# A change to a kernel

A Trainium2 kernel in raw Bass. Each change is traced through the code before it is run; then its result is given, and at the end why.

## The inputs

From the reference program:

~~~python
kernel_name = 'mk_dlrm_tower_d1_rec_r8_e8f7d6'
~~~

The reference program's inputs, by name, type and shape:

~~~text
dense_ctx: float32 [2048, 16]
ids: int32 [2048, 26]
tbl_0: float32 [1250, 32]
tbl_1: float32 [125000, 32]
tbl_2: float32 [1000, 32]
tbl_3: float32 [1250, 32]
tbl_4: float32 [1250, 32]
tbl_5: float32 [12500, 32]
tbl_6: float32 [12500, 32]
tbl_7: float32 [1250, 32]
tbl_8: float32 [125000, 32]
tbl_9: float32 [1250, 32]
tbl_10: float32 [1000, 32]
tbl_11: float32 [1250, 32]
tbl_12: float32 [12500, 32]
tbl_13: float32 [125000, 32]
tbl_14: float32 [1250, 32]
tbl_15: float32 [12500, 32]
tbl_16: float32 [1250, 32]
tbl_17: float32 [1250, 32]
tbl_18: float32 [125000, 32]
tbl_19: float32 [125000, 32]
tbl_20: float32 [1250, 32]
tbl_21: float32 [12500, 32]
tbl_22: float32 [12500, 32]
tbl_23: float32 [1250, 32]
tbl_24: float32 [1250, 32]
tbl_25: float32 [1250, 32]
W_top1: float32 [272, 512]
b_top1: float32 [512]
W_top2: float32 [512, 256]
b_top2: float32 [256]
W_top3: float32 [256, 1]
L0_rec_W1: float32 [128, 26, 26]
L0_rec_b1: float32 [128]
L0_rec_W2: float32 [128, 128, 26]
L0_rec_b2: float32 [128]
~~~

## The kernel

This version passes the check below. Parts that the changes do not touch are left out, as marked.

~~~python
from contextlib import ExitStack
import concourse.bass as bass
from concourse import mybir
P = 128
BATCH, FIELDS, DIM = 2048, 26, 32
TILES = BATCH // P
QUADS = P // DIM
DENSE, HID1, HID2 = 16, 512, 256
M1, M2 = HID1 // P, HID2 // P
HOT = [20, 23, 24, 25, 2, 10]
ORDER = [f for f in range(FIELDS) if f not in HOT] + HOT
HOTS = len(HOT)
COLD = FIELDS - HOTS
HOT_P, HOT_CHUNKS = 125, 10
HOT_CHUNKS_OF = [10, 10, 10, 10, 8, 8]
# ... lines 16 to 21 stand in the diff
K0, L0, U0, V0 = 0, 4, 8, 9
GROUP_OF = [(K0, L0), (L0, U0), (U0, V0), (V0, HALF)]
BLOCK = 32
WITHIN = sum((b - a) * (b - a + 1) // 2 for a, b in GROUP_OF)
KL, KLU = (L0 - K0) * (U0 - L0), U0 - K0
KEPT = KL + KLU
ACROSS = HALF * (HALF + 1) // 2 - WITHIN
ONE_AT, X_AT = WITHIN, BLOCK
NONE_AT = BLOCK + ACROSS
E_AT = 3 * BLOCK
ROWS = [E_AT + HALF, E_AT]
BASE = [0, ROWS[0]]
PAIRS = ROWS[0] + ROWS[1]
COLS = FIELDS + 1
# ... lines 36 to 38 left out
OWN_SLOTS = 3
# ... lines 40 to 44 left out
N_PIECES = 2 * HALF + OWN_SLOTS
TERMS_W = [(b - a) * (HALF - (b - a)) for a, b in GROUP_OF]
TERMS_X = [(U0 - L0) * (HALF - U0) + HALF - V0, (L0 - K0) * (HALF - U0) + HALF - V0, KLU * (HALF - V0), 0]
TERMS = [w + x for w, x in zip(TERMS_W, TERMS_X)]
SPEC = [TERMS[0], TERMS[1], TERMS[2] + KEPT, TERMS[3] + KEPT]
AT_OWN = E_AT
AT_FH = AT_OWN + WITHIN
COMMON = AT_FH + HALF * HALF
WPACK = [[SPEC[g] + COMMON + SPEC[g + 1] for g in (0, 2)] for n in range(2)]
WPACK_AT = [[0, WPACK[0][0]], [sum(WPACK[0]), sum(WPACK[0]) + WPACK[1][0]]]
WPACK_ALL = sum(WPACK[0]) + sum(WPACK[1])
HR = DIM // 2
GR = 8
GROUPS = DIM // GR
GPH = GROUPS // 2
# ... lines 60 to 64 left out
RING = 5
YS = 4
CROSS = [(0, (L0, U0), (K0, L0)), (KL, (U0, V0), (K0, U0)), (KEPT, (V0, HALF), (K0, V0))]
def group(q):
    return [g for g, (a, b) in enumerate(GROUP_OF) if a <= q < b][0]
def bank_columns(n, g):
    return (SPEC[g], 0) if g % 2 == 0 else (0, COMMON)
# ... lines 72 to 80 left out
def wait(engine, sem, count):
    if count > 0:
        engine.wait_ge(sem, count)
def build(nc, ap, tables, out):
    f32, bf16, f16, i32 = mybir.dt.float32, mybir.dt.bfloat16, mybir.dt.float16, mybir.dt.int32
    ALU, ACT = mybir.AluOpType, mybir.ActivationFunctionType
    ctx = ExitStack()
    with ctx:
        def sb(name, shape, dt=f32):
            return ctx.enter_context(nc.sbuf_tensor(name, shape, dt))
        def pb(name, shape):
            return ctx.enter_context(nc.psum_tensor(name, shape, f32))
        def sem(name):
            return ctx.enter_context(nc.semaphore(name))
        idx_all = sb("idx_all", [P, TILES, FIELDS], i32)
        gathered = sb("gathered", [P, RING, FIELDS * DIM])
        et = [sb(f"et{p}", [P, DIM, COLS]) for p in range(2)]
        bd = [sb(f"bd{p}", [P, DIM, QUADS, COLS]) for p in range(2)]
        prod = [sb(f"prod{h}", [P, HR, PAIRS]) for h in range(2)]
        tt = [sb(f"tt{p}", [P, NSLOT, P]) for p in range(2)]
        cw = sb("cw", [P, N_PIECES, P])
        wz1 = sb("wz1", [P, 3, P])
        late = sb("late", [P, 2 * HID1 + M1 * HID2 + M1 * P + M2 * P + 2 * P + 2 * P])
        wt1 = late[:, 0:2 * HID1].rearrange("p (k m) -> p k m", k=2)
        at = 2 * HID1
# ... lines 106 to 114 left out
        y = sb("y", [1, YS, P])
        dense_t = sb("dense_t", [STACK_ROWS, BATCH], bf16)
        wt1d = sb("wt1d", [STACK_ROWS, HID1], bf16)
        small = sb("small", [P, M1 + 2 * M2 + 1])
        bt1, bt2 = small[:, 0:M1], small[:, M1:M1 + M2]
        wt3, b2c = small[:, M1 + M2:M1 + 2 * M2], small[:, M1 + 2 * M2:]
        b2k = sb("b2k", [P, 1])
        ident = sb("ident", [P, P])
        hot_table = sb("hot_table", [HOT_P, HOTS, HOT_CHUNKS, PARTS, DIM], bf16)
        one_hot = sb("one_hot", [P, HOT_CHUNKS, HOTS, P], bf16)
        row_i = sb("row_i", [HOT_P, HOT_CHUNKS], i32)
# ... lines 126 to 132 stand in the diff
        cb_own_blocks = cb_own[:, :, :, :].rearrange("p n (i s) c -> p s (n i) c", s=OWN_SLOTS)
        w2t = bd[1][:, :, :, :].rearrange("p r q s -> p (r q s)")[:, 0:P * FIELDS].rearrange("p (d h) -> p d h", h=P)
        wpack_all = gathered[:, 2:5, :].rearrange("p b f -> p (b f)")[:, 0:WPACK_ALL]
        wpack = [[wpack_all[:, WPACK_AT[n][i]:WPACK_AT[n][i] + WPACK[n][i]] for i in range(2)] for n in range(2)]
# ... lines 137 to 143 stand in the diff
        at += TILES * DENSE
        dense_part = [tt0_mem[:, at:at + TILES * DENSE].bitcast(bf16)[:, i * TILES * DENSE:(i + 1) * TILES * DENSE]
                      .rearrange("p (t f) -> p t f", f=DENSE) for i in range(2)]
# ... lines 147 to 153 stand in the diff
        fold_mem = tt[1][:, :, :].rearrange("p s b -> p (s b)")
        fold_half = fold_mem[:, 0:2 * H3].rearrange("p (n x y d) -> p n x y d", n=2, x=HALF, y=HALF)
        fold_kl = cw[:, :, :].rearrange("p s h -> p (s h)")[:, 0:2 * U0 * STRIPE].rearrange(
# ... lines 157 to 163 left out
        ids_d = nc.dram_tensor("hot_ids_16", (TILES, HOTS * P), f16, kind="Internal").ap()
        ps_t = [pb(f"ps_t{n}", [P, 1024]) for n in range(2)]
        ps_z = pb("ps_z", [P, 512])
        ps_1 = pb("ps_1", [P, 512])
        ps_e = pb("ps_e", [P, 512])
        ps_s = pb("ps_s", [P, 512])
        z1_ps, z2_ps = ps_z[:, 0:P], ps_z[:, P:2 * P]
        ps_2 = ps_1[:, 0:M2 * P]
        y_ps = ps_1[0:1, M2 * P:(M2 + 1) * P]
        e_ps = ps_e[:, 0:HR * COLS].rearrange("p (r s) -> p r s", s=COLS)
        last1_ps = [ps_t[m // 2][:, (m % 2) * 512:(m % 2) * 512 + P] for m in range(M1)]
# ... lines 175 to 194 stand in the diff
        s_fold = sem("s_fold")
        s_own_turned = sem("s_own_turned")
        s_cw_ps, s_cw_ev = sem("s_cw_ps"), sem("s_cw_ev")
        s_hot_parts = sem("s_hot_parts")
        s_wparts = sem("s_wparts")
        s_b2 = sem("s_b2")
        ids_ready = [sem(f"ids_ready{p}") for p in range(2)]
        gather_done = [[sem(f"gather_done{b}{n}") for n in range(2)] for b in range(RING)]
        et_done = sem("et_done")
        one_hot_ready = sem("one_hot_ready")
# ... lines 205 to 221 left out
        DENSE_TURNS = [range(t, t + 4) for t in range(0, TILES, 4)]
        pieces = [(cb_all[:, n, d, :], (S_0 + 1, S_1)[n] + d) for n in range(2) for d in range(HALF)]
        pieces += [(cb_own_turned[:, i * P:(i + 1) * P], S_OWN + i) for i in range(OWN_SLOTS)]
        CW_TURNS = [range(c, min(c + 4, N_PIECES)) for c in range(0, N_PIECES, 4)]
        LAST = TILES - 1
        def hot_count(t):
            return t - FIRST_HOT + 1
        def gathers_of(t, n):
# ... lines 230 to 235 stand in the diff
            sp.dma_start(idx_all[:, :, :], ap["idx"]).then_inc(s_idx, 16)
            sp.dma_start(ids_i[:, :], ap["hot_ids"]).then_inc(s_ids, 16)
            sp.dma_start(wpack_all, ap["wa"]).then_inc(s_pack, 16)
# ... lines 239 to 255 stand in the diff
                wait(sp, z_done, t - 1)
                places = [gx[p], tt[p][:, SLOT_ONE[1], :], tt[p][:, SLOT_ONE[0], :]]
                for i, place in enumerate(places):
                    row, end = GX_FIRST[i], GX_FIRST[i] + GX[i]
                    while row < end:
                        d, a = row // HALF, row % HALF
                        count, at = min(HALF - a, end - row), GX_AT[i] + row - GX_FIRST[i]
                        sp.dma_start(place[at:at + count, :],
                                     tt[p][E_AT + a:E_AT + a + count, S_E + d, :]).then_inc(gx_ready[p], 16)
                        row += count
# ... lines 266 to 281 stand in the diff
            for t in range(TILES - 3, TILES):
                store_y(t)
            for i in range(YS):
                sp.wait_ge(s_out[i], 16 * (TILES // YS))
        @block.gpsimd
        def _(pool):
# ... lines 288 to 291 left out
            nc.gpsimd.iota(row_i[:, :], pattern=[[HOT_P, HOT_CHUNKS]], base=0, channel_multiplier=1
                           ).then_inc(s_rows, 1)
            pool.wait_ge(s_idx, 16)
            for t in range(TILES):
# ... lines 296 to 301 stand in the diff
                        out=gathered[:, b, f * DIM:(f + 1) * DIM], out_offset=None, in_=tables[f],
                        in_offset=bass.IndirectOffsetOnAxis(ap=idx_all[:, t, f:f + 1], axis=0),
                    ).then_inc(gather_done[b][f // HALF], 16)
        @block.vector
        def _(dve):
            nc.vector.memset(dense_s, 0.0).then_inc(s_parts, 1)
            for p in range(2):
                last = nc.vector.memset(et[p][:, :, C_ONE:C_ONE + 1], 1.0)
# ... lines 310 to 315 stand in the diff
            for row, part, _ in STACK:
                if part == 0:
                    nc.vector.tensor_copy(dense_s[:, :, row:row + DENSE], dense_part[0])
            nc.vector.tensor_tensor(dense_n, dense_n, dense_part[0], ALU.subtract).then_inc(s_parts, 1)
# ... lines 320 to 322 left out
            for row, part, _ in STACK:
                if part == 1:
# ... lines 325 to 364 stand in the diff
                    if count:
                        o = cb_all[:, :, :, row:row + count]
                        if second:
                            term = fold_half[:, :, q, p0:q, :].rearrange("p n y d -> p n d y")
# ... lines 369 to 374 stand in the diff
                            "p d (y x) -> p d y x", x=p1 - p0)
                        if second:
                            term = fold_half[:, n, q0:q1, p0:p1, :].rearrange("p x y d -> p d x y")
                        else:
                            term = fold_half[:, n, p0:p1, q0:q1, :].rearrange("p x y d -> p d y x")
                        last = nc.vector.tensor_tensor(o, o, term, ALU.add)
                last.then_inc(s_fold, 1)
            def fold_kept(second):
                for q in range(HALF):
                    row, p0 = within_row(q)
                    g, count = group(q), q - p0 + 1 - second
# ... lines 386 to 389 left out
                    if second:
# ... lines 391 to 393 left out
                    for d0, d1, place in others(g):
                        o = cb_all[:, :, d0:d1, AT_OWN + row:AT_OWN + row + count]
                        nc.vector.tensor_tensor(o, o, term[:, :, place:place + d1 - d0, :], ALU.add)
                xs, ys = (GROUP_OF[1], GROUP_OF[0]) if second else (GROUP_OF[0], GROUP_OF[1])
                at = TERMS_W[int(second)]
                for n in range(2):
                    term = fold_own(*xs, at, at + (ys[1] - ys[0]) * (HALF - U0))[:, n, :, :].rearrange(
                        "p x (y d) -> p x y d", d=HALF - U0).rearrange(
                            "p x y d -> p d x y" if second else "p x y d -> p d y x")
                    o = cb_own[:, n, OWN_FIRST:, 0:KL].rearrange("p d (y x) -> p d y x", x=L0 - K0)
                    nc.vector.tensor_tensor(o, o, term, ALU.add)
                if second:
# ... lines 406 to 409 left out
                last = nc.vector.tensor_tensor(o, o, term, ALU.add)
                last.then_inc(s_fold, 1)
            def one_hots(t):
                dve.wait_ge(ids_ready[t % 2], 16 * (t // 2 + 1))
# ... lines 414 to 420 stand in the diff
                dve.wait_ge(rows_picked[i], hot_count(t))
                fields = ROUNDS[i]
                nf = len(fields)
                f0 = (COLD + fields[0]) * DIM
                nc.vector.tensor_reduce(gathered[:, t % RING, f0:f0 + nf * DIM].rearrange("p (f k) -> p f k", k=DIM),
                                        ps_s[:, 0:nf * PARTS * DIM].rearrange("s (f i d) -> s f d i", i=PARTS, d=DIM),
                                        axis=mybir.AxisListType.X, op=ALU.add).then_inc(rows_placed[i], 1)
            def transposed(t, n):
                p, b = t % 2, t % RING
                wait(dve, bd_ready, t - 1)
                if n == 1:
                    for i in range(2):
                        dve.wait_ge(rows_placed[i], hot_count(t))
                dve.wait_ge(gather_done[b][n], 16 * gathers_of(t, n))
                nc.vector.transpose(
                    et[p][:, :, AT_HALF[n]:AT_HALF[n] + HALF].rearrange("p r f -> p f r"),
# ... lines 437 to 443 stand in the diff
                dve.wait_ge(et_done, 2 * t + n + 1)
                if n == 0:
                    wait(dve, e_read, 2 * t + h)
                else:
                    wait(dve, prod_ready[1 - h], t + h)
                nc.vector.tensor_copy(e_ps[:, :, f0:f0 + HALF], e[:, :, f0:f0 + HALF]).then_inc(e_mirrored, 1)
                if n == 0:
                    wait(dve, t_done[1], GROUPS * (t - 1) + GPH * (h + 1))
                    nc.vector.tensor_copy(prod[h][:, :, E_AT:E_AT + HALF], e[:, :, 0:HALF])
                dve.wait_ge(e_mirrored, mirrored_by(t, h, n))
                def within(q):
                    row, p0 = within_row(q)
                    at, count = BASE[n] + row, q - p0 + 1
                    return nc.vector.tensor_tensor(
                        prod[h][:, :, at:at + count], e[:, :, f0 + p0:f0 + q + 1],
                        e_ps[:, :, f0 + q:f0 + q + 1].broadcast_to([P, HR, count]), ALU.mult)
                def across(row, q0, q1, p0, p1):
                    at, ny, nx = BASE[n] + X_AT + row, q1 - q0, p1 - p0
                    nc.vector.tensor_tensor(
                        prod[h][:, :, at:at + ny * nx].rearrange("p r (y x) -> p r y x", x=nx),
                        e[:, :, f0 + p0:f0 + p1].unsqueeze(2).broadcast_to([P, HR, ny, nx]),
                        e_ps[:, :, f0 + q0:f0 + q1].unsqueeze(3).broadcast_to([P, HR, ny, nx]), ALU.mult)
                for row, (q0, q1), (p0, p1) in CROSS:
                    across(row, q0, q1, p0, p1)
                for q in range(HALF):
                    last = within(q)
                if n == 0:
# ... lines 471 to 508 stand in the diff
                        transposed(s + 1, n)
                if s + 2 < TILES:
                    one_hots(s + 2)
                if s + 1 < TILES:
                    for n in range(2):
                        products(s + 1, 0, n)
# ... lines 515 to 528 stand in the diff
                     dense_bank[i][0:STACK_ROWS, 0:len(ts) * P]).then_inc(s_dn_ev, 1)
            act.wait_ge(s_own0, 1)
# ... lines 531 to 537 stand in the diff
                     bank[:, common + AT_FH:common + COMMON])
                if g >= 2:
                    kept = KL if g == 2 else KEPT
                    at = spec + TERMS[g]
# ... lines 542 to 558 stand in the diff
            def triples_out(t, g, n):
                p = t % 2
                if g == 0 and n == 0:
                    wait(act, z_done, t - 1)
                act.wait_ge(t_done[n], GROUPS * t + g + 1)
                samples = slice(g * GR, (g + 1) * GR)
                c, own = n * C_B, 2 * (1 - n) * BLOCK
                parts = [(0, E_AT, 0, (S_0, S_1)[n], (C_ONE, 0)[n], HALF + 1),
                         (0, BLOCK, E_AT, (S_1, S_0 + 1)[n], c, HALF),
                         (X_AT, BLOCK, own, S_OWN, c + U0 - OWN_FIRST, OWN_SLOTS),
                         (X_AT, BLOCK, own + BLOCK, S_OWN, c + U0 - OWN_FIRST + OWN_SLOTS, OWN_SLOTS)]
                if n == 0:
                    parts.append((E_AT, HALF, E_AT, S_E, C_B, HALF))
                for row, rows, at, s0, c0, count in parts:
                    last = copy(
                        tt[p][at:at + rows, s0:s0 + count, :].rearrange("p s (q r) -> p s q r", q=QUADS)[:, :, :, samples],
                        ps_t[n][row:row + rows, :].rearrange("p (r w) -> p r w", w=RW)[:, :, 0:QUADS * COLS].rearrange(
                            "p r (q s) -> p s q r", q=QUADS)[:, c0:c0 + count, :, :])
                last.then_inc(t_copied[n], 1)
            def z_out(t):
                act.wait_ge(z_done, t + 1)
                wait(act, top1_done, t)
                copy(z[:, 0, :], z1_ps)
                if t == 0:
                    act.wait_ge(s_b2, 1)
                nc.scalar.activation(z[:, 1, :], z2_ps, ACT.Identity, bias=b2k[:, 0:1]).then_inc(z_ready, 1)
            def h1_out(t):
                act.wait_ge(top1_done, t + 1)
                wait(act, top2_done, t)
                if t == 0:
                    act.wait_ge(s_wparts, 5)
                for m in range(M1):
                    last = nc.scalar.activation(h1[:, m, :], ps_1[:, m * P:(m + 1) * P], ACT.Relu,
                                                bias=bt1[:, m:m + 1])
                last.then_inc(h1_ready, 1)
            def h2_out(t):
                act.wait_ge(top2_done, t + 1)
                wait(act, y_done, t)
# ... lines 597 to 600 left out
            def y_out(t):
                act.wait_ge(y_done, t + 1)
                wait(act, s_out[t % YS], 16 * (t // YS))
                copy(y[:, t % YS, :], last_y_ps if t == LAST else y_ps).then_inc(y_ready, 1)
            for q in range(QUADS):
# ... lines 606 to 609 left out
            for q in range(QUADS):
                diagonal(1, q)
            for g in range(GPH):
# ... lines 613 to 617 left out
            for i, turn_pieces in enumerate(CW_TURNS):
                act.wait_ge(s_cw_ps, i + 1)
                bank = cw_bank[i % 2]
# ... lines 621 to 626 stand in the diff
                for n in range(2):
                    triples_out(1, g, n)
            for q in range(QUADS):
                diagonal(2, q)
            for s in range(2, TILES):
# ... lines 632 to 666 left out
        def _(pe):
            pe.wait_ge(s_ident, 1)
            pe.wait_ge(s_parts, 5)
            for i, ts in enumerate(DENSE_TURNS):
                for j, t in enumerate(ts):
# ... lines 672 to 690 stand in the diff
                    if h == 0:
                        pe.wait_ge(bd_ready, t + 1)
                    pe.wait_ge(prod_ready[h], t + 1)
                wait(pe, t_copied[n], GROUPS * t + g)
                for j in range(GR):
                    r = g * GR + j
                    last = nc.tensor.matmul(
                        ps_t[n][0:ROWS[n], j * RW:j * RW + QUADS * COLS],
                        prod[h][:, r - h * HR, BASE[n]:BASE[n] + ROWS[n]],
                        bd[p][:, r, :, :].rearrange("p q s -> p (q s)"), start=True, stop=True)
                last.then_inc(t_done[n], 1)
            def pick_rows(t, i):
                pe.wait_ge(one_hot_ready, hot_count(t))
                wait(pe, rows_placed[1 - i], hot_count(t) - (1 - i))
                for jj, j in enumerate(ROUNDS[i]):
                    chunks = HOT_CHUNKS_OF[j]
                    for c in range(chunks):
                        last = nc.tensor.matmul(ps_s[:, jj * PARTS * DIM:(jj + 1) * PARTS * DIM],
                                                one_hot[0:HOT_P, c, j, :],
                                                hot_table[:, j, c, :, :].rearrange("p i d -> p (i d)"),
                                                start=(c == 0), stop=(c == chunks - 1))
                last.then_inc(rows_picked[i], 1)
            def z2_part(t, lo, hi):
                p = t % 2
                if lo == 0:
                    for n in range(2):
                        pe.wait_ge(t_copied[n], GROUPS * (t + 1))
                    wait(pe, z_ready, t)
                for i in range(lo, hi):
                    nc.tensor.matmul(z2_ps, cw[:, i, :], tt[p][:, pieces[i][1], :],
                                     start=(i == 0), stop=(i == N_PIECES - 1))
            def z1_part(t):
                p = t % 2
                if t == 0:
                    pe.wait_ge(s_wz_added, 1)
                pe.wait_ge(gx_ready[p], MOVED * (t // 2 + 1))
                nc.tensor.matmul(z1_ps, wz1[:, 2, :], gx[p][:, :], start=True, stop=False)
                for n in range(2):
                    last = nc.tensor.matmul(z1_ps, wz1[0:Z1_ROWS[n], n, :], tt[p][0:Z1_ROWS[n], SLOT_ONE[n], :],
                                            start=False, stop=(n == 1))
                last.then_inc(z_done, 1)
            def top1(t):
                if t == 0:
                    pe.wait_ge(s_wparts, 5)
                    pe.wait_ge(s_top, 16 * 2)
                pe.wait_ge(z_ready, t + 1)
                wait(pe, y_ready, t)
                for m in range(M1):
                    cols = slice(m * P, (m + 1) * P)
                    nc.tensor.matmul(ps_1[:, cols], wt1d[:, cols], dense_t[:, t * P:(t + 1) * P],
                                     start=True, stop=False)
                    nc.tensor.matmul(ps_1[:, cols], wt1[:, 0, cols], z[:, 0, :], start=False, stop=False)
                    last = nc.tensor.matmul(ps_1[:, cols], wt1[:, 1, cols], z[:, 1, :], start=False, stop=True)
                last.then_inc(top1_done, 1)
            def top2(t):
                pe.wait_ge(h1_ready, t + 1)
                wait(pe, h2_ready, t)
                wait(pe, y_ready, t)
# ... lines 749 to 753 left out
            def top3(t):
                pe.wait_ge(h2_ready, t + 1)
# ... lines 756 to 769 stand in the diff
                for n in range(2):
                    triples(1, g, n)
            pe.wait_ge(s_fold, 4)
            for i, turn_pieces in enumerate(CW_TURNS):
                if turn_pieces[-1] >= 2 * HALF:
                    pe.wait_ge(s_own_turned, 1)
                wait(pe, s_cw_ev, i - 1)
                bank = cw_bank[i % 2]
                for j, c in enumerate(turn_pieces):
                    last = nc.tensor.transpose(bank[:, j * P:(j + 1) * P], pieces[c][0], ident[:, :])
                last.then_inc(s_cw_ps, 1)
# ... lines 781 to 793 stand in the diff
                triples(s, 0, 0)
                if hot:
                    pick_rows(s + 1, 0)
                triples(s, 0, 1)
                top1(s - 2)
                z2_part(s - 1, 0, 4)
                triples(s, 1, 0)
                if hot:
                    pick_rows(s + 1, 1)
                z2_part(s - 1, 4, 10)
                triples(s, 1, 1)
                z2_part(s - 1, 10, 15)
                triples(s, 2, 0)
                top2(s - 2)
                triples(s, 2, 1)
                z2_part(s - 1, 15, 22)
                top3(s - 2)
                triples(s, 3, 0)
                triples(s, 3, 1)
                z2_part(s - 1, 22, N_PIECES)
                z1_part(s - 1)
            z2_part(LAST, 0, 4)
            top1(LAST - 1)
            z2_part(LAST, 4, 14)
            top2(LAST - 1)
            z2_part(LAST, 14, 22)
            top3(LAST - 1)
            z2_part(LAST, 22, N_PIECES)
# ... lines 822 to 825 left out
            pe.wait_ge(z_ready, TILES)
# ... lines 827 to 841 left out
            for i in range(2):
                pe.wait_ge(rows_placed[i], hot_count(LAST))
# ... lines 844 to 849 left out
def packed_terms():
# ... lines 851 to 873 left out
    for n in range(2):
        own, other = (slice(m * HALF, (m + 1) * HALF) for m in (n, 1 - n))
        f0 = n * HALF
        def terms(w, at, ys, ds, width=None, place=0):
            (y0, y1), (d0, d1) = ys, ds
            width = width or d1 - d0
# ... lines 880 to 882 left out
        for g, (a, b) in enumerate(GROUP_OF):
# ... lines 884 to 892 left out
            if g >= 2:
                x = BASE[n] + X_AT
                w[at:at + KEPT] = w1z[x:x + KEPT]
        for i in range(2):
            w = packs[n][i][SPEC[2 * i]:SPEC[2 * i] + COMMON]
            w[AT_OWN:AT_FH] = w1z[BASE[n]:BASE[n] + WITHIN]
            w[AT_FH:COMMON] = w1q[own, other].reshape(-1)
            w[0:E_AT] = w1p[BASE[1 - n]:BASE[1 - n] + E_AT]
    return np.concatenate([packs[n][i] for n in range(2) for i in range(2)]), z_rows
def laid_out(inputs):
    import numpy as np
    order = np.array(ORDER)
    terms, z_rows = packed_terms()
    w1 = inputs["L0_rec_W1"][:, order][:, :, order]
    rest = [inputs["L0_rec_b1"][:, None], np.zeros((P, 1), np.float32)]
    once = np.concatenate([w1.reshape(P, FIELDS * FIELDS), *rest], axis=1)
    turned = np.concatenate([w1.transpose(0, 2, 1).reshape(P, FIELDS * FIELDS), *rest], axis=1)
    def second(codes):
        single = (codes >= ONE) | (codes % (FIELDS + 1) == 0)
        return np.where(single, ZERO, codes)
    ids = inputs["ids"].reshape(TILES, P, FIELDS)
    arrays = {
        "idx": ids[:, :, order].transpose(1, 0, 2),
        "hot_ids": ids[:, :, HOT].transpose(0, 2, 1).reshape(TILES, HOTS * P),
        "dense": inputs["dense_ctx"].reshape(TILES, P, DENSE).transpose(1, 0, 2),
        "wa": once[:, terms], "wb": turned[:, second(terms)],
        "za": once[:, z_rows].transpose(2, 1, 0), "zb": turned[:, second(z_rows)].transpose(2, 1, 0),
        "w2t": inputs["L0_rec_W2"][:, :, order].transpose(1, 2, 0),
# ... lines 921 to 931 stand in the diff
    arrays["wd"] = wd
    arrays["small"] = np.concatenate([inputs["b_top1"].reshape(M1, P).T, inputs["b_top2"].reshape(M2, P).T,
                                      inputs["W_top3"].reshape(M2, P).T, inputs["L0_rec_b2"][:, None]], axis=1)
    arrays.update({t: inputs[t] for t in TABLES})
    return {name: np.ascontiguousarray(a) for name, a in arrays.items()}
def kernel(**inputs):
    import numpy as np
# ... lines 939 to 942 left out
    arrays, ap = {}, {}
    for name, a in laid_out({k: np.asarray(v) for k, v in inputs.items()}).items():
        arrays[f"in_{name}"] = a
        ap[name] = nc.dram_tensor(f"in_{name}", a.shape, mybir.dt.from_np(a.dtype), kind="ExternalInput").ap()
    out = nc.dram_tensor("out", (BATCH, 1), mybir.dt.float32, kind="ExternalOutput").ap()
    build(nc, ap, [ap[t] for t in TABLES], out)
    result = run_bass_kernel_spmd(nc, [arrays], core_ids=[0])
    return result.results[0]["out"]
~~~

## The check

Each version is built for the chip and then run in the instruction-level simulator with its race detector on. The run must end, and the outputs must be finite and agree with the reference within bounds. A version can fail by a data race, a semaphore race, a deadlock, NaN or inf, wrong values, a read of memory that it has not written, or a refusal by the build. The simulator fills memory that was never written with NaN and refuses most reads of bytes that still belong to an earlier tile. The race detector takes semaphore waits and drains, with what follows from them, as order. Queue order serves between TensorE's matmuls and transposes, except in the row-tile case below; on another engine it does not order a compute instruction's write after an earlier compute instruction's read, whatever the distance. It also counts as data races, when nothing orders them, two engines on one PSUM bank and 32-partition quadrant, reads included; two matmuls from different row tiles of one tiling mode into one bank and quadrant; and two Pool instructions in which different Q7 cores both read or both write the same 16 partitions, the cores being counted from each operand's start partition. A wait on an engine's compute instruction covers its earlier compute instructions. Most reads of SBUF or PSUM bytes last written under another tensor's name are refused, padding included.

## Change 1, to the kernel above

~~~diff
--- before.py
+++ after.py
@@ -16,6 +16,7 @@
 ROUNDS = [range(0, 3), range(3, 6)]
 PARTS = 3
 FIRST_HOT = 0
+PICKS_AT = [17, 21]
 STACK = [(0, 0, 0), (DENSE, 1, 0), (2 * DENSE, 2, 0), (64, 0, 1), (64 + DENSE, 1, 1), (96, 0, 2)]
 STACK_ROWS = 96 + DENSE
 HALF = FIELDS // 2
@@ -126,7 +127,7 @@
         row_no = sb("row_no", [HOT_P, HOT_CHUNKS])
         ids_i = sb("ids_i", [TILES, HOTS * P], i32)
         ids_h = sb("ids_h", [TILES, HOTS * P], f16)
-        ids_b = [sb(f"ids_b{p}", [HOT_P, HOTS, P + 2], f16) for p in range(2)]
+        ids_b = [sb(f"ids_b{p}", [P, HOTS, P + 2], f16) for p in range(2)]
         cb_own = sb("cb_own", [P, 2, OWN_BLOCKS, BLOCK])
         uv_mem = sb("uv_mem", [P, 2 * (HALF - U0) * max(TERMS[2:])])
         cb_all = late[:, 0:2 * HALF * P].rearrange("p (n d c) -> p n d c", n=2, d=HALF)
@@ -137,7 +138,7 @@
         tt0_mem = tt[0][:, :, :].rearrange("p s b -> p (s b)")
         wpack_t = tt0_mem[:, 0:WPACK_ALL]
         HOT_F = HOTS * HOT_CHUNKS * DIM
-        hot_n = tt0_mem[0:HOT_P, WPACK_ALL:WPACK_ALL + HOT_F].rearrange("p (j c d) -> p j c d", j=HOTS, d=DIM)
+        hot_n = tt0_mem[:, WPACK_ALL:WPACK_ALL + HOT_F].rearrange("p (j c d) -> p j c d", j=HOTS, d=DIM)
         at = WPACK_ALL + HOT_F
         dense_flat = tt0_mem[:, at:at + TILES * DENSE]
         dense_n = dense_flat.rearrange("p (t f) -> p t f", f=DENSE)
@@ -147,7 +148,7 @@
         at += TILES * DENSE
         wz1_t = tt0_mem[:, at:at + 3 * P].rearrange("p (i h) -> p i h", h=P)
         assert at + 3 * P <= NSLOT * P
-        wd = prod[0][:, :, :].rearrange("p r c -> p (r c)")[0:STACK_ROWS, 0:HID1]
+        wd = gathered[:, 2:5, :].rearrange("p b f -> p (b f)")[0:STACK_ROWS, WPACK_ALL:WPACK_ALL + HID1]
         dense_s = prod[1][:, :, :].rearrange("p r c -> p (r c)")[:, 0:TILES * STACK_ROWS].rearrange(
             "p (t f) -> p t f", f=STACK_ROWS)
         H3, STRIPE, STRIPE_UV = HALF ** 3, max(TERMS), max(TERMS[2:])
@@ -175,20 +176,20 @@
         last2_ps = [ps_1[:, 0:P], ps_e[:, 0:P]]
         last_y_ps = ps_s[0:1, 0:P]
         dense_bank = [ps_z, ps_1, ps_e, ps_s]
-        base_bank = [ps_z[:, :], ps_1[:, :], ps_e[:, :], ps_s[:, :], ps_t[0][:, 0:512], ps_t[0][:, 512:],
-                     ps_t[1][:, 0:512], ps_t[1][:, 512:]]
+        base_bank = [ps_z[:, :], ps_1[:, :], ps_t[0][:, 0:512], ps_t[0][:, 512:], ps_t[1][:, 0:512], ps_t[1][:, 512:]]
         cw_bank = [ps_z, ps_1]
         s_idx, s_pack, s_w2, s_dense = sem("s_idx"), sem("s_pack"), [sem("s_w2a"), sem("s_w2b")], sem("s_dense")
         s_wz, s_hot, s_ids, s_wd, s_top = sem("s_wz"), sem("s_hot"), sem("s_ids"), sem("s_wd"), sem("s_top")
         s_small = sem("s_small")
         s_ident0, s_ident, s_rows = sem("s_ident0"), sem("s_ident"), sem("s_rows")
         s_parts = sem("s_parts")
-        s_ids_d = sem("s_ids_d")
+        s_ids_16, s_ids_d = sem("s_ids_16"), sem("s_ids_d")
+        s_row_no = sem("s_row_no")
         s_packed = sem("s_packed")
         s_wz_added = sem("s_wz_added")
         s_ones = sem("s_ones")
         s_prodc = sem("s_prodc")
-        s_zero = sem("s_zero")
+        s_zero = [sem(f"s_zero{p}") for p in range(2)]
         s_own0 = sem("s_own0")
         s_dn_ps, s_dn_ev = sem("s_dn_ps"), sem("s_dn_ev")
         s_base_ps, s_base_ev = sem("s_base_ps"), sem("s_base_ev")
@@ -230,6 +231,11 @@
             whole = HALF if n == 0 else HALF
             cold = HALF if n == 0 else HALF - HOTS
             return sum(whole if u < FIRST_HOT else cold for u in range(t % RING, t + 1, RING))
+        def spread_ids(queue, t):
+            wait(queue, one_hot_ready, hot_count(t - 2))
+            queue.dma_start(ids_b[t % 2][:, :, 0:P], ids_d[t:t + 1, :].rearrange("a (j s) -> a j s", s=P)
+                            .partition_broadcast(P).rearrange("p a j s -> p (a j) s")
+                            ).then_inc(ids_ready[t % 2], 16)
         block = ctx.enter_context(nc.Block())
         @block.sync
         def _(sp):
@@ -239,17 +245,12 @@
             sp.dma_start(wpack_t, ap["wb"]).then_inc(s_pack, 16)
             w2_half = [slice(i * HALF, (i + 1) * HALF) for i in range(2)]
             sp.dma_start(w2t[:, w2_half[0], :], ap["w2t"][:, w2_half[0], :]).then_inc(s_w2[0], 16)
-            sp.dma_start(wd, ap["wd"]).then_inc(s_wd, 16)
             sp.dma_start(hot_n, ap["hot"]).then_inc(s_hot, 16)
             sp.dma_start(w2t[:, w2_half[1], :], ap["w2t"][:, w2_half[1], :]).then_inc(s_w2[1], 16)
+            sp.dma_start(wd, ap["wd"]).then_inc(s_wd, 16)
             sp.dma_start(wz1[:, :, :], ap["za"]).then_inc(s_wz, 16)
             sp.dma_start(wz1_t, ap["zb"]).then_inc(s_wz, 16)
             sp.dma_start(small[:, :], ap["small"]).then_inc(s_small, 16)
-            def spread_ids(t):
-                wait(sp, one_hot_ready, hot_count(t - 2))
-                sp.dma_start(ids_b[t % 2][:, :, 0:P], ids_d[t:t + 1, :].rearrange("a (j s) -> a j s", s=P)
-                             .partition_broadcast(HOT_P).rearrange("p a j s -> p (a j) s")
-                             ).then_inc(ids_ready[t % 2], 16)
             def move_gx(t):
                 p, k = t % 2, t // 2
                 sp.wait_ge(t_copied[0], GROUPS * (t + 1))
@@ -266,16 +267,14 @@
             def store_y(t):
                 sp.wait_ge(y_ready, t + 1)
                 sp.dma_start(out[t * P:(t + 1) * P, :].rearrange("b a -> a b"), y[:, t % YS, :]).then_inc(s_out[t % YS], 16)
-            sp.wait_ge(s_hot_parts, 1)
-            sp.dma_start(ids_d, ids_h[:, :]).then_inc(s_ids_d, 16)
             sp.wait_ge(s_ids_d, 16)
-            spread_ids(0)
-            spread_ids(1)
-            spread_ids(2)
+            spread_ids(sp, 2)
+            sp.wait_ge(s_base_ps, FIELDS)
+            sp.dma_start(bd[1][:, :, :, :].rearrange("p r q s -> p (r q s)"), ap["zeros"]).then_inc(s_zero[1], 16)
             sp.wait_ge(s_cw_ps, len(CW_TURNS))
             for t in range(TILES):
                 if t + 3 < TILES:
-                    spread_ids(t + 3)
+                    spread_ids(sp, t + 3)
                 move_gx(t)
                 if t >= 3:
                     store_y(t - 3)
@@ -296,6 +295,7 @@
                 b = t % RING
                 if t == 2:
                     pool.wait_ge(s_base_ps, FIELDS)
+                    pool.wait_ge(s_wparts, 5)
                 wait(pool, et_done, 2 * (t - RING + 1))
                 for f in range(FIELDS if t < FIRST_HOT else COLD):
                     pool.indirect_dma_start(
@@ -310,6 +310,10 @@
             last.then_inc(s_ones, 1)
             nc.vector.memset(cb_all[:, :, :, AT_OWN + WITHIN:], 0.0)
             nc.vector.memset(cb_own[:, :, :, :], 0.0).then_inc(s_own0, 1)
+            dve.wait_ge(s_ids, 16)
+            nc.vector.tensor_copy(ids_h[:, :], ids_i[:, :]).then_inc(s_ids_16, 1)
+            dve.wait_ge(s_rows, 1)
+            nc.vector.tensor_copy(row_no[:, :], row_i[:, :]).then_inc(s_row_no, 1)
             dve.wait_ge(s_dense, 16)
             nc.vector.tensor_copy(dense_part[0], dense_n).then_inc(s_parts, 1)
             dve.wait_ge(s_parts, 2)
@@ -325,40 +329,19 @@
                     nc.vector.tensor_copy(dense_s[:, :, row:row + DENSE], dense_part[1])
             nc.vector.tensor_tensor(dense_s[:, :, 2 * DENSE:3 * DENSE], dense_n, dense_part[1], ALU.subtract
                                     ).then_inc(s_parts, 1)
-            dve.wait_ge(s_ids, 16)
-            nc.vector.tensor_copy(ids_h[:, :], ids_i[:, :]).then_inc(s_hot_parts, 1)
-            dve.wait_ge(s_rows, 1)
-            nc.vector.tensor_copy(row_no[:, :], row_i[:, :]).then_inc(s_hot_parts, 1)
             dve.wait_ge(s_pack, 32)
             nc.vector.tensor_tensor(wpack_all, wpack_all, wpack_t, ALU.add).then_inc(s_packed, 1)
-            lower, last_part = slice(64, STACK_ROWS), slice(96, STACK_ROWS)
-            dve.wait_ge(s_wd, 16)
-            nc.vector.tensor_copy(wt1d[0:64, :], wd[0:64])
-            for i, (rows, left) in enumerate(((lower, lower), (lower, last_part))):
-                nc.vector.tensor_copy(wt1d[rows, :], wd[rows]).then_inc(s_wparts, 1)
-                dve.wait_ge(s_wparts, 2 * i + 1)
-                nc.vector.tensor_tensor(wd[left], wd[left], wt1d[left, :], ALU.subtract).then_inc(s_wparts, 1)
-                dve.wait_ge(s_wparts, 2 * i + 2)
-            nc.vector.tensor_copy(wt1d[last_part, :], wd[last_part]).then_inc(s_wparts, 1)
-            dve.wait_ge(s_hot, 16)
-            for i in range(PARTS):
-                nc.vector.tensor_copy(hot_table[:, :, :, i, :], hot_n).then_inc(s_hot_parts, 1)
-                dve.wait_ge(s_hot_parts, 2 * i + 3)
-                if i < PARTS - 1:
-                    nc.vector.tensor_tensor(hot_n, hot_n, hot_table[:, :, :, i, :], ALU.subtract).then_inc(s_hot_parts, 1)
-                    dve.wait_ge(s_hot_parts, 2 * i + 4)
-            HOT_PARTS_DONE = 2 + 2 * PARTS - 1
-            dve.wait_ge(s_wz, 32)
-            nc.vector.tensor_tensor(wz1[:, :, :], wz1[:, :, :], wz1_t, ALU.add).then_inc(s_wz_added, 1)
-            dve.wait_ge(s_dn_ps, len(DENSE_TURNS))
-            dve.wait_ge(s_wparts, 5)
-            for h in range(2):
-                for n in range(2):
-                    at, none = BASE[n] + ONE_AT, BASE[n] + NONE_AT
-                    nc.vector.memset(prod[h][:, :, none:none + E_AT - NONE_AT], 0.0)
-                    last = nc.vector.memset(prod[h][:, :, at:at + 1], 1.0)
-            last.then_inc(s_prodc, 1)
-            def fold(second):
+            def dense_weights():
+                lower, last_part = slice(64, STACK_ROWS), slice(96, STACK_ROWS)
+                dve.wait_ge(s_wd, 16)
+                nc.vector.tensor_copy(wt1d[0:64, :], wd[0:64])
+                for i, (rows, left) in enumerate(((lower, lower), (lower, last_part))):
+                    nc.vector.tensor_copy(wt1d[rows, :], wd[rows]).then_inc(s_wparts, 1)
+                    dve.wait_ge(s_wparts, 2 * i + 1)
+                    nc.vector.tensor_tensor(wd[left], wd[left], wt1d[left, :], ALU.subtract).then_inc(s_wparts, 1)
+                    dve.wait_ge(s_wparts, 2 * i + 2)
+                nc.vector.tensor_copy(wt1d[last_part, :], wd[last_part]).then_inc(s_wparts, 1)
+            def fold_within(second):
                 for q in range(HALF):
                     row, p0 = within_row(q)
                     count = q - p0 + 1 - second
@@ -369,6 +352,7 @@
                         else:
                             term = fold_half[:, :, p0:q + 1, q, :].rearrange("p n x d -> p n d x")
                         nc.vector.tensor_tensor(o, o, term, ALU.add)
+            def fold_across(second):
                 for row, (q0, q1), (p0, p1) in CROSS:
                     for n in range(2):
                         o = cb_all[:, n, :, X_AT + row:X_AT + row + (q1 - q0) * (p1 - p0)].rearrange(
@@ -414,7 +398,7 @@
                 for i in range(2):
                     wait(dve, rows_picked[i], hot_count(t - 1))
                 for c in range(HOT_CHUNKS):
-                    last = nc.vector.tensor_scalar(one_hot[0:HOT_P, c, :, :], ids_b[t % 2][:, :, 0:P],
+                    last = nc.vector.tensor_scalar(one_hot[0:HOT_P, c, :, :], ids_b[t % 2][0:HOT_P, :, 0:P],
                                                    row_no[:, c:c + 1], None, ALU.is_equal)
                 last.then_inc(one_hot_ready, 1)
             def place_rows(t, i):
@@ -437,7 +421,7 @@
                     gathered[:, b, n * HALF * DIM:(n + 1) * HALF * DIM].rearrange("p (f k) -> p f k", k=DIM)
                 ).then_inc(et_done, 1)
             def mirrored_by(t, h, n):
-                return t * 4 + (n * 2 + h if t == 0 else h * 2 + n) + 1
+                return 4 * t + 2 * h + n + 1
             def products(t, h, n):
                 e = et[t % 2][:, h * HR:(h + 1) * HR, :]
                 f0 = AT_HALF[n]
@@ -471,38 +455,69 @@
                     last.then_inc(e_read, 1)
                 if n == 1:
                     last.then_inc(prod_ready[h], 1)
+            dve.wait_ge(s_dn_ps, len(DENSE_TURNS))
+            for h in range(2):
+                for n in range(2):
+                    at, none = BASE[n] + ONE_AT, BASE[n] + NONE_AT
+                    nc.vector.memset(prod[h][:, :, none:none + E_AT - NONE_AT], 0.0)
+                    last = nc.vector.memset(prod[h][:, :, at:at + 1], 1.0)
+            last.then_inc(s_prodc, 1)
+            dve.wait_ge(s_row_no, 1)
             one_hots(0)
+            dve.wait_ge(s_hot, 16)
+            hot_rows = hot_n[0:HOT_P]
+            for i in range(PARTS):
+                nc.vector.tensor_copy(hot_table[:, :, :, i, :], hot_rows).then_inc(s_hot_parts, 1)
+                dve.wait_ge(s_hot_parts, 2 * i + 1)
+                if i < PARTS - 1:
+                    nc.vector.tensor_tensor(hot_rows, hot_rows, hot_table[:, :, :, i, :], ALU.subtract
+                                            ).then_inc(s_hot_parts, 1)
+                    dve.wait_ge(s_hot_parts, 2 * i + 2)
             transposed(0, 0)
             dve.wait_ge(s_prodc, 1)
             dve.wait_ge(s_ones, 1)
-            dve.wait_ge(s_base_ev, FIELDS)
+            dve.wait_ge(s_dn_ev, len(DENSE_TURNS))
+            products(0, 0, 0)
             place_rows(0, 0)
-            products(0, 0, 0)
+            dense_weights()
             place_rows(0, 1)
-            products(0, 1, 0)
             transposed(0, 1)
-            for h in range(2):
-                products(0, h, 1)
+            products(0, 0, 1)
+            for n in range(2):
+                products(0, 1, n)
             one_hots(1)
             dve.wait_ge(s_own0, 1)
-            fold(0)
+            dve.wait_ge(s_base_ev, FIELDS)
+            fold_within(0)
             place_rows(1, 0)
+            fold_across(0)
+            place_rows(1, 1)
+            transposed(1, 0)
+            products(1, 0, 0)
+            transposed(1, 1)
+            products(1, 0, 1)
             dve.wait_ge(s_fold, 1)
-            fold(1)
-            transposed(1, 0)
-            place_rows(1, 1)
-            transposed(1, 1)
-            for n in range(2):
-                products(1, 0, n)
+            fold_within(1)
+            fold_across(1)
             dve.wait_ge(s_fold, 2)
             fold_kept(0)
             dve.wait_ge(s_fold, 3)
             fold_kept(1)
-            for s in range(1, TILES):
+            dve.wait_ge(s_wz, 32)
+            nc.vector.tensor_tensor(wz1[:, :, :], wz1[:, :, :], wz1_t, ALU.add).then_inc(s_wz_added, 1)
+            for n in range(2):
+                products(1, 1, n)
+            one_hots(2)
+            transposed(2, 0)
+            products(2, 0, 0)
+            for n in range(2):
+                place_rows(2, n)
+            transposed(2, 1)
+            products(2, 0, 1)
+            one_hots(3)
+            for s in range(2, TILES):
                 for n in range(2):
                     products(s, 1, n)
-                if s == 1:
-                    one_hots(2)
                 if s + 1 < TILES:
                     for n in range(2):
                         place_rows(s + 1, n)
@@ -515,14 +530,19 @@
         @block.scalar
         def _(act):
             act.dma_start(dense_n, ap["dense"]).then_inc(s_dense, 16)
+            act.wait_ge(s_ids_16, 1)
+            act.dma_start(ids_d, ids_h[:, :]).then_inc(s_ids_d, 16)
             def copy(dst, src):
                 return nc.scalar.activation(dst, src, ACT.Copy)
-            def zero(p):
-                return nc.scalar.activation(bd[p][:, :, :, :].rearrange("p r q s -> p r (q s)"),
+            def zero():
+                return nc.scalar.activation(bd[0][:, :, :, :].rearrange("p r q s -> p r (q s)"),
                                             ident[:, 0:QUADS * COLS].unsqueeze(1).broadcast_to([P, DIM, QUADS * COLS]),
                                             ACT.Copy, scale=0.0)
             act.wait_ge(s_ident, 1)
-            zero(0).then_inc(s_zero, 1)
+            zero().then_inc(s_zero[0], 1)
+            act.wait_ge(s_ids_d, 16)
+            for t in range(2):
+                spread_ids(act, t)
             for i, ts in enumerate(DENSE_TURNS):
                 act.wait_ge(s_dn_ps, i + 1)
                 copy(dense_t[:, ts[0] * P:(ts[-1] + 1) * P],
@@ -531,7 +551,7 @@
             for x in range(FIELDS):
                 n, q = x // HALF, x % HALF
                 g = group(q)
-                bank, (common, spec) = base_bank[x % 8], bank_columns(n, g)
+                bank, (common, spec) = base_bank[x % len(base_bank)], bank_columns(n, g)
                 act.wait_ge(s_base_ps, x + 1)
                 copy(cb_all[:, 1 - n, q, 0:AT_FH], bank[:, common:common + AT_FH])
                 copy(fold_half[:, n, q, :, :].rearrange("p y d -> p (y d)"),
@@ -542,17 +562,14 @@
                     copy(cb_own[:, 1 - n, OWN_FIRST + q - U0, 0:kept], bank[:, at:at + kept])
                 copy(fold_own(q, q + 1, 0, TERMS[g])[:, 1 - n, :, :].rearrange("p x c -> p (x c)"),
                      bank[:, spec:spec + TERMS[g]]).then_inc(s_base_ev, 1)
-            act.wait_ge(s_base_ps, FIELDS)
-            zero(1).then_inc(s_zero, 1)
-            act.wait_ge(s_small, 16)
-            nc.scalar.mul(b2k[:, :], b2c, float(DIM)).then_inc(s_b2, 1)
             def diagonal(t, q):
                 p = t % 2
                 rows = slice(q * DIM, (q + 1) * DIM)
                 if q == 0:
                     wait(act, t_done[1], GROUPS * (t - 1))
                     act.wait_ge(et_done, 2 * t + 2)
-                    act.wait_ge(s_zero, min(t + 1, 2))
+                    if t < 2:
+                        act.wait_ge(s_zero[p], (1, 16)[p])
                 last = copy(bd[p][rows, :, q, :], et[p][rows, :, :])
                 if q == QUADS - 1:
                     last.then_inc(bd_ready, 1)
@@ -621,6 +638,8 @@
                 last = copy(cw[:, turn_pieces[0]:turn_pieces[-1] + 1, :].rearrange("p s h -> p (s h)"),
                             bank[:, 0:len(turn_pieces) * P])
                 last.then_inc(s_cw_ev, 1)
+            act.wait_ge(s_small, 16)
+            nc.scalar.mul(b2k[:, :], b2c, float(DIM)).then_inc(s_b2, 1)
             act.dma_start(wt1[:, :, :], ap["wt1"]).then_inc(s_top, 16)
             act.dma_start(wt2[:, :, :], ap["wt2"]).then_inc(s_top, 16)
             for g in range(GPH, GROUPS):
@@ -672,19 +691,6 @@
                     last = nc.tensor.transpose(dense_bank[i][0:STACK_ROWS, j * P:(j + 1) * P], dense_s[:, t, :],
                                                ident[:, :])
                 last.then_inc(s_dn_ps, 1)
-            pe.wait_ge(s_packed, 1)
-            for x in range(FIELDS):
-                n, g = x // HALF, group(x % HALF)
-                if x % HALF == 0:
-                    pe.wait_ge(s_w2[n], 16)
-                if x < 4:
-                    pe.wait_ge(s_dn_ev, x + 1)
-                wait(pe, s_base_ev, x - 7)
-                width = SPEC[g] + COMMON
-                at = 0 if g % 2 == 0 else SPEC[g - 1]
-                nc.tensor.matmul(base_bank[x % 8][:, 0:width], w2t[:, x, :], wpack[n][g // 2][:, at:at + width],
-                                 start=True, stop=True).then_inc(s_base_ps, 1)
-            pe.wait_ge(s_base_ev, FIELDS)
             def triples(t, g, n):
                 p, h = t % 2, g // GPH
                 if g % GPH == 0 and n == 0:
@@ -756,14 +762,27 @@
                 for c in range(M2):
                     last = nc.tensor.matmul(y_ps, wt3[:, c:c + 1], h2[:, c, :], start=(c == 0), stop=(c == M2 - 1))
                 last.then_inc(y_done, 1)
-            pe.wait_ge(s_hot_parts, 7)
-            for i in range(2):
-                pick_rows(0, i)
+            pe.wait_ge(s_packed, 1)
+            pe.wait_ge(s_dn_ev, len(DENSE_TURNS))
+            for x in range(FIELDS):
+                n, g = x // HALF, group(x % HALF)
+                if x % HALF == 0:
+                    pe.wait_ge(s_w2[n], 16)
+                wait(pe, s_base_ev, x + 1 - len(base_bank))
+                width = SPEC[g] + COMMON
+                at = 0 if g % 2 == 0 else SPEC[g - 1]
+                nc.tensor.matmul(base_bank[x % len(base_bank)][:, 0:width], w2t[:, x, :],
+                                 wpack[n][g // 2][:, at:at + width], start=True, stop=True).then_inc(s_base_ps, 1)
+                if x == PICKS_AT[0]:
+                    pe.wait_ge(s_hot_parts, 5)
+                if x in PICKS_AT:
+                    pick_rows(0, PICKS_AT.index(x))
+            pe.wait_ge(s_base_ev, FIELDS)
             pe.wait_ge(s_prodc, 1)
             for g in range(GROUPS):
                 for n in range(2):
                     triples(0, g, n)
-                if g == 2:
+                if g == 1:
                     pick_rows(1, 0)
             pick_rows(1, 1)
             for g in range(GPH):
@@ -781,13 +800,12 @@
             triples(1, GPH, 0)
             triples(1, GPH, 1)
             pick_rows(2, 0)
+            triples(1, GPH + 1, 0)
             pe.wait_ge(s_cw_ev, len(CW_TURNS))
             z2_part(0, 0, 10)
-            triples(1, GPH + 1, 0)
+            triples(1, GPH + 1, 1)
             pick_rows(2, 1)
-            z2_part(0, 10, 20)
-            triples(1, GPH + 1, 1)
-            z2_part(0, 20, N_PIECES)
+            z2_part(0, 10, N_PIECES)
             z1_part(0)
             for s in range(2, TILES):
                 hot = s + 1 < TILES
@@ -921,11 +939,12 @@
         "wt1": inputs["W_top1"][0:2 * P].reshape(2, P, HID1).transpose(1, 0, 2),
         "wt2": inputs["W_top2"].reshape(M1, P, HID2).transpose(1, 0, 2),
     }
-    hot = np.zeros((HOT_P, HOTS, HOT_CHUNKS, DIM), np.float32)
+    hot = np.zeros((P, HOTS, HOT_CHUNKS, DIM), np.float32)
     for j, f in enumerate(HOT):
         chunks = HOT_CHUNKS_OF[j]
-        hot[:, j, 0:chunks] = inputs[f"tbl_{f}"].reshape(chunks, HOT_P, DIM).transpose(1, 0, 2)
+        hot[0:HOT_P, j, 0:chunks] = inputs[f"tbl_{f}"].reshape(chunks, HOT_P, DIM).transpose(1, 0, 2)
     arrays["hot"] = hot
+    arrays["zeros"] = np.zeros((P, DIM * QUADS * COLS), np.float32)
     wd = np.zeros((STACK_ROWS, HID1), np.float32)
     for row, _, _ in STACK:
         wd[row:row + DENSE] = inputs["W_top1"][2 * P:]
~~~

### Trace

1. Hunks in order.
 - `PICKS_AT = [17, 21]` is new.
 - `ids_b` and `hot_n` grow from 125 to 128 partitions.
 - `wd` moves from `prod[0]` to `gathered` slots 2 to 4, after `WPACK_ALL`.
 - `base_bank` drops `ps_e` and `ps_s`, going from 8 banks to 6.
 - Semaphores `s_ids_16` and `s_row_no` are added, and `s_zero` becomes a pair.
 - `spread_ids` takes a queue; tiles 0 and 1 go to ACT.
 - SP loads `wd` later and zeroes `bd[1]` by DMA.
 - Pool at t == 2 also waits `s_wparts` 5.
 - DVE: id copies come earlier, `dense_weights` is a function, `fold` is split, `mirrored_by` is simplified, the startup order is rewritten, and the `wz1` add moves after `fold_kept(1)`.
 - ACT: `zero(1)` is gone and `b2k` comes later.
 - PE: base matmuls are interleaved with picks, and tile 0 `z2_part` splits change.
 - Host: `hot` is padded and `zeros` is added.

2. `wd` placement. TERMS_W = [36,36,12,36] and TERMS_X = [24,24,32,0], so TERMS = [60,60,44,36] and SPEC = [60,60,68,60]. WITHIN = 31 and COMMON = 96+31+169 = 296. WPACK is 416 and 424, so WPACK_ALL = 1680. `wd` covers 1680 to 2192 of 3*832 = 2496, all inside slot 4, disjoint from `wpack_all`. Could a gather overwrite it? `s_wparts` climbs 1, 2, 3, 4, 5 in `dense_weights`, and Pool waits 5 before tile 2. Closed.

3. Ids. DVE writes `ids_h` and increments `s_ids_16`; ACT waits 1 and stores to `ids_d` (`s_ids_d` 16). ACT and SP each wait 16 before spreading. Tiles 0 and 1 have hot_count(-2) = -1 and hot_count(-1) = 0, so no slot wait is needed. Tile 2 on SP waits `one_hot_ready` 1, which follows DVE's wait on `ids_ready[0]` 16. No count can be met by two DMAs at once. `row_no` is covered by `s_row_no` 1.

4. `bd[1]` zeroing. SP waits `s_base_ps` 26, so the last read of `w2t` has finished. `zeros` is [128, 3456], and 32*4*27 = 3456. `diagonal(1, 0)` waits `s_zero[1]` 16. Closed.

5. PSUM. Base matmul x waits `s_base_ev` x+1-6, which frees the bank of x-6. Dense banks are evacuated by `s_dn_ev` 4 before PE continues and before DVE touches `ps_e` in `products(0, 0, 0)`. `ps_s` goes to `pick_rows(0, 0)` at x = 17, then `place_rows(0, 0)`, then `pick_rows(0, 1)` at x = 21 after `rows_placed[0]` 1. Base matmuls no longer touch either bank. Closed.

6. Deadlock at startup? Pick (0,0) needs `s_hot_parts` 5 and `one_hot_ready` 1, both before any DVE wait on base work. `products(0, 0, 0)` waits `t_done[1]` at -4+2, so not at all. PE then finishes x = 21 to 25, and DVE passes `s_base_ev` 26. Pick (1,0) after g == 1 needs `one_hot_ready` 2, given before the fold. Pick (1,1) needs `rows_placed[0]` 2, given after `fold_within(0)`. No cycle.

7. Mirror order. Tile 0 now runs (h,n) = (0,0), (0,1), (1,0), (1,1), giving counts 1, 2, 3, 4 = 4t+2h+n+1; tile 1 gives 5 to 8 and tile 15 ends at 64. Closed.

8. Folds against `tt[1]`. `fold_half` lies in `tt[1]`, floats 0 to 2*2197 = 4394 on every partition. Previously `fold(1)` was issued before `products(1, 0, n)`, so `prod_ready[0]` 2 implied both folds over `fold_half`. Now the order is `products(1, 0, 1)`, then `dve.wait_ge(s_fold, 1)`, then `fold_within(1)` and `fold_across(1)`. Can ACT overwrite `tt[1]` meanwhile? `products(1, 0, 1)` raises `prod_ready[0]` to 2, `et_done` is 4, and ACT runs `diagonal(1, q)`. PE's `triples(1, 0, n)` waits only `bd_ready`, `prod_ready[0]` 2 and `t_copied`; its `pe.wait_ge(s_fold, 4)` stands after the GPH groups. ACT's `triples_out(1, 0, n)` waits `wait(act, z_done, 0)`, which is empty, and `t_done[n]` 5, then writes `tt[1]` slots. Nothing printed orders that write after `fold_within(1)`. Lines 613 to 617 of ACT are left out and could hold a wait on `s_fold`, so this is strong but not fully closed.

9. The `wz1` add against `tt[0]`. It reads `wz1_t`, now after `fold_kept(1)`. Start: 1680 + 6*10*32 = 3600, + 256 = 3856, + 256 = 4112; end 4496. That is slots 32 to 35 of `tt[0]`. `triples_out(0, g, n)` writes `tt[0]`: 14 slots at S_0, 14 around S_1, 3 at S_OWN, and 13 at S_E on partitions 96 to 108. Those runs come to about 44 slots. The S constants are left out, but the assert puts `wz1_t` within NSLOT slots, and a dense layout puts these four in a written run.

10. Does anything hold ACT back? For t = 0 its only printed waits are the empty `z_done` and `t_done[n]` g+1. PE's tile 0 triples need `prod_ready` 1, `bd_ready` 1 and `s_prodc`, none after the add. `s_wz_added` is awaited only in `z1_part(0)`. In the old order the add preceded every product, so `prod_ready` covered it; now it covers nothing.

11. Is the read at least ordered after those writes? DVE waited `rows_picked[1]` 2, and that pick follows `triples(0, 3, n)`, which waited `t_copied[n]` 3. So groups 0 to 2 are ordered before the add and merely give it overwritten bytes. Group 3 is the fourth `t_copied` increment. PE waits for it only at `triples(1, 0, n)`, and DVE has no later wait that follows that before the add: its remaining waits are on its own `s_fold` and `s_wz`. Group 3 writes samples 24 to 31 of each quarter slot, inside `wz1_t`. So an ACT write and a DVE read are unordered.

12. Remaining places. `transposed(2, 0)` overwrites `et[0]`, and DVE's `s_fold` waits after `products(0, 1, 1)` cover the old reads. `hot_n`, `wpack_t` and `dense_n` are all consumed before `products(0, 0, 0)`. `prod[1]` constants follow `s_dn_ps` 4. The Trainium skill's page on PSUM restricts DMA only from PSUM, and the new DMAs touch SBUF and DRAM alone.

13. Two moves drop an implied order: `products(1, 0, n)` ahead of the second fold over `tt[1]`, and the `wz1` add behind tile 0's copies into `tt[0]`. The first is met earlier. The second also spoils `wz1` values, but with an unordered ACT/DVE pair beside it. A data race is the expected first failure, wrong values the runner-up.

Verdict before the run: it fails with a data race (chance of passing: 5 in 100).

### Result

The version failed with a data race.

~~~text
RaceCondition: Single-core race (core 0)
WRITE(tt0) without proper synchronization with prior op WRITE(tt0) that updates s_wz to 32, but this WRITE only waited on s_wz >= 0. The prior op is SDMA packets on HWDGE queue of SP (qSPDynamicHW) engines 0,1,2,3,4,5,6,7,8,9,10,11,12,13,14,15 (#9 on engine 0).
Prior Instruction I-61 :  SP DMACopy out=[dt.float32@tt0_set+4112:[[5632, 128], [1, 384]]] in=[dt.float32@in_zb_set:[[384, 128], [1, 384]]] queue=qSPDynamicHW mode=Copy oob_is_err=True cce_op=AluOpType.bypass single_packet=False ant_dge_precooked=True  update:S[s_wz]+=16
Current Instruction I-3383 : ACT Activation out=[dt.float32@tt0_set+544640:[[5632, 13], [32, 52], [1, 8]]] in=[dt.float32@ps_t0_set+98318:[[1024, 13], [1, 13], [27, 4], [128, 8]], 0, 1, 0] func=ActivationFunctionType.Copy  update:S[t_copied0]++1
~~~

## Trying a fix

Steps 9 and 10 found it: group 0's S_E copy (slots 31 to 43) overwrites `wz1_t` at 4112; the message pairs it with the `zb` DMA, not step 11's read. The `s_wz` wait and add must precede `prod_ready[0]` 1. Step 8's fold needs order on ACT.

~~~diff
--- before.py
+++ after.py
@@ -481,4 +481,6 @@
             place_rows(0, 0)
             dense_weights()
+            dve.wait_ge(s_wz, 32)
+            nc.vector.tensor_tensor(wz1[:, :, :], wz1[:, :, :], wz1_t, ALU.add).then_inc(s_wz_added, 1)
             place_rows(0, 1)
             transposed(0, 1)
@@ -504,6 +506,4 @@
             dve.wait_ge(s_fold, 3)
             fold_kept(1)
-            dve.wait_ge(s_wz, 32)
-            nc.vector.tensor_tensor(wz1[:, :, :], wz1[:, :, :], wz1_t, ALU.add).then_inc(s_wz_added, 1)
             for n in range(2):
                 products(1, 1, n)
@@ -627,4 +627,5 @@
             for q in range(QUADS):
                 diagonal(1, q)
+            act.wait_ge(s_fold, 2)
             for g in range(GPH):
                 for n in range(2):
~~~

The add now precedes `products(0, 0, 1)`, so `prod_ready[0]` 1, the triples and `t_done` order tile 0's copies after both the DMA and the add. ACT's wait for `s_fold` 2 orders tile 1's copies after both folds over `fold_half`. DVE needs nothing from ACT beyond `diagonal(1, q)` to give that count, and SP's `zb` load waits on nothing, so no cycle arises. A fault hidden behind the first, perhaps in left-out lines, is the remaining risk. Chance of passing: 84 in 100.

The patched version passed the check.

The pass confirms that moving the wait and add cures the `tt0` race. "must precede `prod_ready[0]` 1" is too strong: ACT could instead wait for `s_wz_added`, given the add placed where no cycle forms. "Step 8's fold needs order on ACT" guesses at lines 613 to 617: the need for that wait is not shown. The patched version was not run on a chip.

## Why change 1 failed

The check's rule decides the case: semaphore waits and drains, with what follows from them, are order between engines, and that holds between a DMA's write and a later engine's write as well as for a read. By the message, nothing that the ACT write had waited on covered `s_wz`. Before the change, DVE's wait and add stood ahead of `products`, so the order reached ACT through `prod_ready[0]`, PE and `t_done[0]`.

A chip can be harmed (not run). By the code the add follows tile 0's group 0 to 2 copies, so where the `zb` data landed before them it sums sample data into `wz1` on partitions 96 to 108. `z1_part` uses all partitions of `wz1[:, 2, :]`.

The trace in hindsight. The forecast of a data race was right. Steps 9 and 10 decided it.

Step 11 is false in saying groups 0 to 2 "merely give it overwritten bytes": their writes are also unordered with the `zb` DMA, and the message names group 0, not group 3. It is also false that DVE's remaining waits are only on `s_fold` and `s_wz`: `transposed(1, n)` and `products(1, 0, n)` wait too, on `gather_done` and on `t_done[1]` 2 among others, though none of these follows group 3's copy. Step 13's "The first is met earlier" is false: the message is in `tt0`, at tile 0, before any tile 1 copy.

Step 9 guessed a dense layout; the message settles S_E at slot 31 and 44 slots in all. Step 8 rested on left-out ACT lines, and the runs leave it open.

To carry over. When an engine's wait for a DMA, with the read behind it, is moved past an increment from which other engines took their order, check that each later write of that memory is still ordered after the DMA as well as after the reader.
